# A change to a kernel

A Trainium2 kernel in raw Bass. Each change is traced through the code before it is run; then its result is given, and at the end why.

## The inputs

From the reference program:

~~~python
kernel_name = 'mk_seq_postln_d1_jaxref_r4_5884d6'
~~~

The reference program's inputs, by name, type and shape:

~~~text
L0_attn_x: float32 [4, 2048, 256]
L0_attn_W_in: float32 [256, 1024]
L0_attn_conv_w: float32 [512, 4]
L0_attn_conv_b: float32 [512]
L0_attn_W_x: float32 [512, 48]
L0_attn_W_dt: float32 [16, 512]
L0_attn_b_dt: float32 [512]
L0_attn_A_log: float32 [512, 16]
L0_attn_D: float32 [512]
L0_attn_W_out: float32 [512, 256]
L0_ffn_w_gate: int32 [768, 256]
L0_ffn_w_up: int32 [768, 256]
L0_ffn_w_down: int32 [256, 768]
~~~

## The kernel

This version passes the check below. Parts that the changes do not touch are left out, as marked.

~~~python
from contextlib import ExitStack
import concourse.bass as bass
from concourse import mybir
F32 = mybir.dt.float32
I32 = mybir.dt.int32
ALU = mybir.AluOpType
ACT = mybir.ActivationFunctionType
P = 128
T = 512
TT = T // P
KCONV = 4
HALO = KCONV - 1
LN_EPS = 1e-5
W_SCALE = 1.0 / 127.0
EXP_SET = "natural_log_exp_and_others"
SILU_SET = "silu_and_others"
FILL_AT = {"xin0": (0, 0), "xin1": (1, 2), "yt0": (4,), "yt1": (5,), "yt2": (6,), "xin2": (6, 7), "yt3": (7,),
           "xin3": (8, 8), "conv0": (9, 10, 10, 11), "conv1": (12, 12, 13, 14), "o0": (14, 14, 15, 15),
           "o1": (15, 16, 16, 16), "o2": (16, 17, 17, 17), "o3": (18, 18, 18, 18), "conv2": (19, 19, 20, 21),
           "conv3": (21, 22, 23, 23), "x1t0": (24,), "x1t1": (24,), "res0": (24, 25), "gate0": (26, 26),
           "gate1": (27, 28), "gate2": (28, 29), "gate3": (30, 30), "gate4": (31, 32), "gate5": (32, 33),
           "res1": (34, 34), "res2": (35, 36), "dtb": (36, 37, 38, 38), "res3": (39, 40), "ct": (40, 40, 40, 41),
           "dt0": (41,), "up0": (42, 42), "up1": (43, 44), "up2": (44, 45), "dt1": (46,), "up3": (46, 47),
           "up4": (48, 48), "up5": (49, 50), "dt2": (50,), "down0": (51, 51, 51, 52, 52, 52), "dt3": (53,),
           "down1": (53, 53, 54, 54, 54, 55), "down2": (55, 55, 55, 56, 56, 56), "down3": (57, 57, 57, 57, 58, 58)}
FILLS = list(FILL_AT)
FRONT = ("xin", "conv", "res", "dtb", "ct", "dt")
F_FILLS = [name for name in FILLS if name.rstrip("0123456789") in FRONT]
K_FILLS = [name for name in FILLS if name not in F_FILLS]
NF, NK = len(F_FILLS), len(K_FILLS)
F_AT = {name: n for n, name in enumerate(F_FILLS)}
K_AT = {name: n for n, name in enumerate(K_FILLS)}
FILL_BANKS, HT_BANKS = 3, 3
TURN_AT = (0, 0, 1, 2)
ACT_LAG, DVE_LAG, POOL_LAG = 3, 1, 5
def filled(names, beat, lag):
    return [name for name in names if FILL_AT[name][-1] == beat - lag]
STATS1 = FILL_AT["o3"][-1] + DVE_LAG
RSTD1, SHIFT1, NORM1 = STATS1 + ACT_LAG, STATS1 + 2, STATS1 + 2 + ACT_LAG
STATS2 = FILL_AT["down3"][-1] + DVE_LAG
RSTD2, SHIFT2, NORM2 = STATS2 + 1, STATS2 + 2, STATS2 + 3
SILU_U = FILL_AT["conv3"][-1] + ACT_LAG
SILU_G = FILL_AT["gate5"][-1] + ACT_LAG
SILU_Z = FILL_AT["res3"][-1] + ACT_LAG
AHEAD = 4
SILUS = sorted((SILU_U, SILU_Z, SILU_G))
DT_LAG = 3
GATE_Y = [FILL_AT[f"yt{m}"][-1] + DVE_LAG + POOL_LAG for m in range(4)]
TIMES_U = [min(60 + m, FILL_AT[f"dt{m}"][-1] + DT_LAG + POOL_LAG) for m in range(4)]
assert NORM2 < 64 and all(b - a > AHEAD + 1 for a, b in zip(SILUS, SILUS[1:]))
assert max(FILL_AT[f"dt{m}"][-1] for m in range(4)) + DT_LAG < 64
def mamba_swiglu(nc, x, x_t, w_in, conv_w, conv_b, w_x, w_dt, b_dt, a_log, d_skip, w_out, w_gate_t, w_up_t,
                 w_down_t, out):
    rows, DM = x.shape
    DI = w_out.shape[0]
    NS = a_log.shape[1]
    R = w_dt.shape[0]
    HID = w_down_t.shape[0]
    SEQ = 2048
    NCH = rows // T
    PER_SEQ = SEQ // T
    KK, DB, HB = DM // P, DI // P, HID // P
    NH = NS * DB
    NHT = NS * TT
    PIECE = 2
    NB = NS // PIECE
    assert NH == NHT and DB == TT == 4 and KK == 2 and HB == 6 and NS == 16 and R == 16
    DBU = 4
# ... lines 69 to 71 left out
    b_rows = nc.dram_tensor("b_rows", [NS, T], F32, kind="Internal").ap()
    with ExitStack() as ctx:
        def sb(name, shape, dt=F32):
            return ctx.enter_context(nc.sbuf_tensor(name, shape, dt))
        def bank(name):
            return ctx.enter_context(nc.psum_tensor(name, [P, T], F32))
        def sem(name):
            return ctx.enter_context(nc.semaphore(name))
        win_s = sb("win_s", [P, KK, 2 * DI])
        wx_s = sb("wx_s", [P, DB, 48])
        wc_s = sb("wc_s", [P, DB, NS])
        wdt_s = sb("wdt_s", [R + 1, DI])
        wout_s = sb("wout_s", [P, DB, DM])
        wg_s = sb("wg_s", [P, KK, HID])
        wu_s = sb("wu_s", [P, KK, HID])
        wd_s = sb("wd_s", [P, HB, DM])
        convw_s = sb("convw_s", [P, DB, KCONV])
        convb_s = sb("convb_s", [P, DB])
        a_s = sb("a_s", [P, DB, NS])
        d_s = sb("d_s", [P, DB])
        diag = sb("diag", [P, DB, KCONV, P])
# ... lines 93 to 98 left out
        delta = sb("delta", [P, 2, DB, T])
        du = sb("du", [P, 2, DB, T])
        xd = sb("xd", [48, T])
        ct = sb("ct", [P, 2, TT, NS])
        brep = sb("brep", [P, 2, PIECE, T])
        dbu = sb("dbu", [P, DBU, T])
        da_ahead = sb("da_ahead", [P, AHEAD, T])
        h = sb("h", [P, 2, DB, T])
        carry = sb("carry", [P, 2, NS, DB])
        acc = sb("acc", [P, 2, TT, DI])
        kb = sb("kb", [P, HB, T])
        xr = sb("xr", [P, 2, TT, DM])
        x1t = sb("x1t", [P, KK, T])
        bn = sb("bn", [P, TT, 6])
        mean_gap, mean2, sq = sb("mean_gap", [P, TT]), sb("mean2", [P, TT]), sb("sq", [P, TT])
        rstd = sb("rstd", [P, TT])
        nmr = sb("nmr", [P, TT])
        da = [bank(f"da{n}") for n in range(2)]
        ht = [bank(f"ht{n}") for n in range(HT_BANKS)]
        fill_banks = [bank(f"fill{n}") for n in range(FILL_BANKS)]
        win_loaded, conv_loaded, w_loaded = sem("win_loaded"), sem("conv_loaded"), sem("w_loaded")
        ident_zero, ident_ready, tiles_set = sem("ident_zero"), sem("ident_ready"), sem("tiles_set")
        diag_ready, a_exp, a_ready, w_ready = sem("diag_ready"), sem("a_exp"), sem("a_ready"), sem("w_ready")
        da_ready, dbu_ready, h_ready = sem("da_ready"), sem("dbu_ready"), sem("h_ready")
        ht_ready, acc_done = sem("ht_ready"), sem("acc_done")
        carry_saved, carry_reset = sem("carry_saved"), sem("carry_reset")
        xt_loaded, fp_ready, xin_ready = sem("xt_loaded"), sem("fp_ready"), sem("xin_ready")
        res_raw, conv_raw, u_ready, z_ready = sem("res_raw"), sem("conv_raw"), sem("u_ready"), sem("z_ready")
        xd_ready, ct_ready, softplus_step = sem("xd_ready"), sem("ct_ready"), sem("softplus_step")
        delta_ready, du_ready, b_written = sem("delta_ready"), sem("du_ready"), sem("b_written")
        b_loaded = [sem(f"b_loaded{n}") for n in range(2)]
        xr_loaded = [sem(f"xr_loaded{n}") for n in range(2)]
        kp_ready, skip_done = sem("kp_ready"), sem("skip_done")
        y_ready, res1_done, x1t_ready = sem("y_ready"), sem("res1_done"), sem("x1t_ready")
        gate_raw, gate_ready, hid_ready = sem("gate_raw"), sem("gate_ready"), sem("hid_ready")
        res2_done, bn_done, stats_ready = sem("res2_done"), sem("bn_done"), sem("stats_ready")
        stats_step = sem("stats_step")
        rstd_step, nmr_ready, x1_ready = sem("rstd_step"), sem("nmr_ready"), sem("x1_ready")
        o_ready, out_stored = sem("o_ready"), sem("out_stored")
        block = ctx.enter_context(nc.Block())
        def after(eng, semaphore, value):
            if not isinstance(value, int) or value > 0:
                eng.wait_ge(semaphore, value)
        def fill_bank(name):
            return fill_banks[FILLS.index(name) % FILL_BANKS]
        def ahead(beat):
            for start in SILUS:
                if start < beat <= start + AHEAD:
                    return beat - start - 1
            return None
        def steps(eng, step):
            step(0, 0, None)
            with eng.Fori(0, (NCH - 2) // 2) as j:
                step(2 * j + 1, 1, j)
                step(2 * j + 2, 0, j)
            step(NCH - 1, 1, None)
        @block.sync
        def _(sp):
            def load_xt(token):
                sp.dma_start(xt_s[:, :, :], xt_v[:, :, bass.ds(token, T)]).then_inc(xt_loaded, 16)
            def tokens(flat, start):
                return flat[bass.ds(start, T * DM)].rearrange("(t p d) -> p t d", p=P, t=TT)
            def load_x(c, par):
                sp.dma_start(xr[:, par, :, :], tokens(x_flat, c * (T * DM))).then_inc(xr_loaded[par], 16)
            def write_b(c):
                for half in range(2):
                    after(sp, b_loaded[half], 8 * NB * c)
                after(sp, xd_ready, 2 * c + 2)
                sp.dma_start(b_rows, xd[32:32 + NS, :]).then_inc(b_written, 16)
            def spread_b(c, p, later=0):
                if p == 0:
                    after(sp, b_written, c * 16 + 16 * (later + 1))
                else:
                    after(sp, dbu_ready, c * NH + (later * NH + (p - 1) * PIECE * DB))
                sp.dma_start(brep[:, p % 2, :, :],
                             b_rows[p * PIECE:(p + 1) * PIECE, :].partition_broadcast(P)).then_inc(b_loaded[p % 2], 16)
# ... lines 175 to 178 left out
            w_x_v = w_x.rearrange("(m p) n -> p m n", p=P)
            sp.dma_start(wx_s[:, :, 0:R], w_x_v[:, :, 0:R]).then_inc(w_loaded, 16)
            sp.dma_start(wx_s[:, :, 32:32 + NS], w_x_v[:, :, R:R + NS]).then_inc(w_loaded, 16)
            sp.dma_start(wc_s[:, :, :], w_x_v[:, :, R + NS:R + 2 * NS]).then_inc(w_loaded, 16)
            sp.dma_start(wdt_s[0:R, :], w_dt).then_inc(w_loaded, 16)
            sp.dma_start(wdt_s[R:R + 1, :], b_dt.rearrange("(a n) -> a n", a=1)).then_inc(w_loaded, 16)
            sp.dma_start(a_s[:, :, :], a_log.rearrange("(m p) n -> p m n", p=P)).then_inc(w_loaded, 16)
            sp.dma_start(d_s[:, :], d_skip).then_inc(w_loaded, 16)
            sp.dma_start(wout_s[:, :, :], w_out.rearrange("(m p) n -> p m n", p=P)).then_inc(w_loaded, 16)
            for tile, w in ((wg_s, w_gate_t), (wu_s, w_up_t), (wd_s, w_down_t)):
                sp.dma_start(tile[:, :, :].bitcast(I32), w.rearrange("(k p) n -> p k n", p=P)).then_inc(w_loaded, 16)
            load_x(0, 0)
            load_x(1, 1)
            after(sp, fp_ready, F_AT["res3"] + 1)
            load_xt(T)
            write_b(0)
            spread_b(0, 0)
            spread_b(0, 1)
            def step(i, par, j):
                first, last = [isinstance(i, int) and i == c for c in (0, NCH - 1)]
                for p in range(2, NB):
                    spread_b(i, p)
                if not last:
                    write_b(i + 1)
                    after(sp, dbu_ready, i * NH + (NB - 1) * PIECE * DB)
                    load_xt((i + 2) % NCH * T)
                    spread_b(i, 0, 1)
                    spread_b(i, 1, 1)
                if not first:
                    sp.wait_ge(o_ready, TT * i)
                    sp.dma_start(tokens(out_flat, (i - 1) * (T * DM)), xr[:, 1 - par, :, :]).then_inc(out_stored, 16)
                if not first and not last:
                    sp.wait_ge(out_stored, 16 * i)
                    load_x(i + 1, 1 - par)
            steps(sp, step)
            after(sp, o_ready, TT * NCH)
            sp.dma_start(tokens(out_flat, (NCH - 1) * T * DM), xr[:, (NCH - 1) % 2, :, :]).then_inc(out_stored, 16)
            sp.wait_ge(xt_loaded, 16 * (NCH + 1))
            sp.wait_ge(out_stored, 16 * NCH)
            sp.wait_ge(b_written, 16 * NCH)
        @block.tensor
        def _(pe):
            taken = {}
            for m in range(4):
                taken[f"xin{m}"] = (xin_ready, DB + 1, m + 2)
                taken[f"conv{m}"] = (conv_raw, DB, m + 1)
                taken[f"res{m}"] = (res_raw, DB, m + 1)
                taken[f"dt{m}"] = (delta_ready, DB, m + 1)
                taken[f"yt{m}"] = (skip_done, DB, m + 1)
                taken[f"o{m}"] = (res1_done, TT, m + 1)
                taken[f"down{m}"] = (res2_done, TT, TT + m + 1)
            taken["dtb"] = (xd_ready, 2, 2)
            taken["ct"] = (ct_ready, 1, 1)
            for k in range(KK):
                taken[f"x1t{k}"] = (x1t_ready, KK, k + 1)
            for m in range(HB):
                taken[f"gate{m}"] = (gate_raw, HB, m + 1)
                taken[f"up{m}"] = (hid_ready, HB, m + 1)
            def wait_bank(i, name):
                n, back_by, seen = FILLS.index(name), 0, False
                while True:
                    n -= FILL_BANKS
                    if n < 0:
                        n = max(k for k in range(len(FILLS)) if (k - n) % FILL_BANKS == 0)
                        back_by += 1
                        if isinstance(i, int) and i - back_by < -1:
                            return
                    front = FILLS[n] in F_FILLS
                    later = (1 if front else -1) - back_by
                    if isinstance(i, int) and not 0 <= i + later < NCH or not front and seen:
                        continue
                    s, per, count = taken[FILLS[n]]
                    pe.wait_ge(s, i * per + (later * per + count))
                    if front or not back_by:
                        return
                    seen = True
            def in_proj(c, name, m, k):
                if k == 0:
                    pe.wait_ge(xt_loaded, 16 * (c + 1))
                    wait_bank(c - 1, name)
                mm = nc.tensor.matmul(fill_bank(name)[:, :], win_s[:, k, m * P:(m + 1) * P], xt_s[:, k, :],
                                      start=(k == 0), stop=(k == KK - 1))
                if k == KK - 1:
                    mm.then_inc(fp_ready, 1)
            def conv(c, name, m, k):
                if k == 0:
                    pe.wait_ge(xin_ready, c * (DB + 1) + m + 2)
                    wait_bank(c - 1, name)
                mm = nc.tensor.matmul(fill_bank(name)[:, :], diag[:, m, k, :], xin[:, m, k:k + T],
                                      start=(k == 0), stop=(k == KCONV - 1))
                if k == KCONV - 1:
                    mm.then_inc(fp_ready, 1)
            def dt_b(c, par, m):
                if m == 0:
                    pe.wait_ge(u_ready, c + 1)
                    wait_bank(c - 1, "dtb")
                mm = nc.tensor.matmul(fill_bank("dtb")[0:48, :], wx_s[:, m, :], u[:, par, m, :],
                                      start=(m == 0), stop=(m == DB - 1))
                if m == DB - 1:
                    mm.then_inc(fp_ready, 1)
            def c_rows(c, par, t):
                if t == 0:
                    wait_bank(c - 1, "ct")
                for m in range(DB):
                    mm = nc.tensor.matmul(fill_bank("ct")[:, t * NS:(t + 1) * NS], u[:, par, m, t * P:(t + 1) * P],
                                          wc_s[:, m, :], start=(m == 0), stop=(m == DB - 1))
                if t == TT - 1:
                    mm.then_inc(fp_ready, 1)
            def dt_proj(c, name, m):
                pe.wait_ge(xd_ready, 2 * c + 1)
                wait_bank(c - 1, name)
                nc.tensor.matmul(fill_bank(name)[:, :], wdt_s[:, m * P:(m + 1) * P], xd[0:R + 1, :],
                                 start=True, stop=True).then_inc(fp_ready, 1)
            def turn_sum(c, name, par, m):
                pe.wait_ge(acc_done, (c + 1) * NHT)
                wait_bank(c + 1, name)
                for t in range(TT):
                    mm = nc.tensor.transpose(fill_bank(name)[:, t * P:(t + 1) * P],
                                             acc[:, par, t, m * P:(m + 1) * P], ident[:, :])
                mm.then_inc(kp_ready, 1)
            def out_proj(c, name, t, m):
                if m == 0:
                    pe.wait_ge(y_ready, (c + 1) * DB)
                    wait_bank(c + 1, name)
                mm = nc.tensor.matmul(fill_bank(name)[:, 0:DM], kb[:, m, t * P:(t + 1) * P], wout_s[:, m, :],
                                      start=(m == 0), stop=(m == DB - 1))
                if m == DB - 1:
                    mm.then_inc(kp_ready, 1)
            def turn_x1(c, name, par, k):
                pe.wait_ge(x1_ready, (c + 1) * TT)
                wait_bank(c + 1, name)
                for t in range(TT):
                    mm = nc.tensor.transpose(fill_bank(name)[:, t * P:(t + 1) * P],
                                             xr[:, par, t, k * P:(k + 1) * P], ident[:, :])
                mm.then_inc(kp_ready, 1)
            def hidden(c, name, w, n, k):
                if k == 0:
                    pe.wait_ge(x1t_ready, (c + 1) * KK)
                    wait_bank(c + 1, name)
                mm = nc.tensor.matmul(fill_bank(name)[:, :], w[:, k, n * P:(n + 1) * P], x1t[:, k, :],
                                      start=(k == 0), stop=(k == KK - 1))
                if k == KK - 1:
                    mm.then_inc(kp_ready, 1)
            def down(c, name, t, n):
                if n == 0:
                    pe.wait_ge(hid_ready, (c + 1) * HB)
                    wait_bank(c + 1, name)
                mm = nc.tensor.matmul(fill_bank(name)[:, 0:DM], kb[:, n, t * P:(t + 1) * P], wd_s[:, n, :],
                                      start=(n == 0), stop=(n == HB - 1))
                if n == HB - 1:
                    mm.then_inc(kp_ready, 1)
            def fill(i, par, beat, front, back):
                for name, beats in FILL_AT.items():
                    if not (front if name in F_FILLS else back):
# ... lines 333 to 361 left out
            def turn(i, q):
                n, t = q // TT, q % TT
                pe.wait_ge(h_ready, i * NH + (n + 1) * DB)
                after(pe, acc_done, i * NHT + ht_before(q) + 1)
                for m in range(DB):
                    mm = nc.tensor.transpose(ht[q % HT_BANKS][:, m * P:(m + 1) * P],
                                             h[:, n % 2, m, t * P:(t + 1) * P], ident[:, :])
                mm.then_inc(ht_ready, 1)
            def ht_before(q):
                return q - HT_BANKS if q >= HT_BANKS else max(p for p in range(NHT) if (p - q) % HT_BANKS == 0) - NHT
            def turns(i, beat):
                n = beat // TT - 1
                for t in range(TT):
                    if TURN_AT[t] == beat % TT:
                        turn(i - 1 if n < 0 else i, (NS - 1 if n < 0 else n) * TT + t)
# ... lines 377 to 382 left out
            def step(i, par, j):
                first, last = [isinstance(i, int) and i == c for c in (0, NCH - 1)]
                for beat in range(NH):
                    if not first or beat >= DB:
                        turns(i, beat)
                    fill(i, 1 - par, beat, not last, not first)
# ... lines 389 to 394 left out
        def _(act):
            def copy(dst, src):
                return nc.scalar.activation(dst, src, ACT.Copy)
            def front(c, par, beat, j):
                if beat == 0:
                    start = T + HALO * (j % 2) if j is not None and par == 0 else T
                    after(act, xin_ready, c * (DB + 1))
                    copy(xin[:, :, 0:HALO], xin[:, :, bass.ds(start, HALO)]).then_inc(xin_ready, 1)
                for name in filled(F_FILLS, beat, ACT_LAG):
                    m = int(name[-1]) if name[-1].isdigit() else 0
                    b = fill_bank(name)
                    act.wait_ge(fp_ready, c * NF + F_AT[name] + 1)
                    if name[:3] == "xin":
                        act.wait_ge(xin_ready, c * (DB + 1) + 1)
                        copy(xin[:, m, HALO:HALO + T], b[:, :]).then_inc(xin_ready, 1)
                    elif name[:3] == "res":
                        after(act, y_ready, (c - 2) * DB + m + 1)
                        copy(z[:, par, m, :], b[:, :]).then_inc(res_raw, 1)
                    elif name[:4] == "conv":
                        after(act, skip_done, (c - 2) * DB + m + 1)
                        nc.scalar.activation(u[:, par, m, :], b[:, :], ACT.Identity,
                                             bias=convb_s[:, m:m + 1]).then_inc(conv_raw, 1)
                    elif name == "dtb":
                        after(act, b_written, 16 * c)
                        copy(xd[0:R, :], b[0:R, :]).then_inc(xd_ready, 1)
                        copy(xd[32:32 + NS, :], b[32:32 + NS, :]).then_inc(xd_ready, 1)
                    elif name == "ct":
                        copy(ct[:, par, :, :], b[:, 0:TT * NS].rearrange("p (t n) -> p t n", n=NS))\
                            .then_inc(ct_ready, 1)
                    else:
                        d = delta[:, par, m, :]
                        done = (c * DB + m) * 3
                        nc.scalar.activation(d, b[:, :], ACT.Abs).then_inc(softplus_step, 1)
                        act.wait_ge(softplus_step, done + 1)
                        nc.scalar.activation(d, d, ACT.Exp, scale=-1.0).then_inc(softplus_step, 1)
                        act.wait_ge(softplus_step, done + 2)
                        nc.scalar.activation(d, d, ACT.Ln, bias=1.0).then_inc(softplus_step, 1)
            def silu_u(c, par):
                nc.scalar.preload_act_table_set(SILU_SET)
                act.wait_ge(conv_raw, (c + 1) * DB)
                nc.scalar.activation(u[:, par, :, :], u[:, par, :, :], ACT.Silu).then_inc(u_ready, 1)
                nc.scalar.preload_act_table_set(EXP_SET)
            def silu_g(c):
                nc.scalar.preload_act_table_set(SILU_SET)
                act.wait_ge(gate_raw, (c + 1) * HB)
                nc.scalar.activation(kb[:, :, :], kb[:, :, :], ACT.Silu).then_inc(gate_ready, 1)
                nc.scalar.preload_act_table_set(EXP_SET)
            def silu_z(c, par):
                nc.scalar.preload_act_table_set(SILU_SET)
                act.wait_ge(res_raw, (c + 1) * DB)
                nc.scalar.activation(z[:, par, :, :], z[:, par, :, :], ACT.Silu).then_inc(z_ready, 1)
                nc.scalar.preload_act_table_set(EXP_SET)
            def reciprocal_std(c, which):
                if which:
                    act.wait_ge(x1_ready, TT * (c + 1))
                elif isinstance(c, int):
                    after(act, o_ready, TT * c)
                act.wait_ge(stats_ready, 2 * c + which + 1)
                nc.scalar.activation(rstd[:, :], sq[:, :], ACT.Ln, bias=eps_s[:, 0:1], scale=1.0 / DM).then_inc(rstd_step, 1)
                act.wait_ge(rstd_step, 2 * (2 * c + which) + 1)
                nc.scalar.activation(rstd[:, :], rstd[:, :], ACT.Exp, scale=-0.5).then_inc(rstd_step, 1)
            def normalise(c, par, which, done):
                act.wait_ge(nmr_ready, 2 * c + which + 1)
                for t in range(TT):
                    nc.scalar.activation(xr[:, par, t, :], xr[:, par, t, :], ACT.Identity, bias=nmr[:, t:t + 1],
                                         scale=rstd[:, t:t + 1]).then_inc(done, 1)
            def back(c, par, beat):
                for name in filled(K_FILLS, beat, ACT_LAG):
                    n = int(name[-1])
                    b = fill_bank(name)
                    if name[:3] == "x1t":
                        act.wait_ge(kp_ready, c * NK + K_AT[name] + 1)
                        copy(x1t[:, n, :], b[:, :]).then_inc(x1t_ready, 1)
                    elif name[:4] == "gate":
                        act.wait_ge(kp_ready, c * NK + K_AT[name] + 1)
                        copy(kb[:, n, :], b[:, :]).then_inc(gate_raw, 1)
                for which, (rstd_at, norm_at, done) in enumerate(((RSTD1, NORM1, x1_ready), (RSTD2, NORM2, o_ready))):
                    if beat == rstd_at:
                        reciprocal_std(c, which)
                    if beat == norm_at:
                        normalise(c, par, which, done)
            def exp(i, par, beat):
                n, m = beat // DB, beat % DB
                if n == 0:
                    act.wait_ge(delta_ready, i * DB + m + 1)
                slot = ahead(beat)
                if slot is None:
# ... lines 482 to 491 left out
            nc.scalar.preload_act_table_set(EXP_SET)
            act.wait_ge(w_loaded, 16 * 11)
            nc.scalar.activation(a_s[:, :, :], a_s[:, :, :], ACT.Exp).then_inc(a_exp, 1)
            act.wait_ge(conv_loaded, 32)
            act.wait_ge(tiles_set, 5)
            for beat in range(NH):
                front(0, 0, beat, None)
                if beat == SILU_U:
                    silu_u(0, 0)
                if beat == SILU_Z:
                    silu_z(0, 0)
            act.wait_ge(a_ready, 1)
            def step(i, par, j):
                first, last = [isinstance(i, int) and i == c for c in (0, NCH - 1)]
                for beat in range(NH):
                    if ahead(beat) is None:
                        exp(i, par, beat)
                    if not first:
                        back(i - 1, 1 - par, beat)
                    if not last:
                        front(i + 1, 1 - par, beat, j)
                    if beat in SILUS:
                        for b in range(beat + 1, beat + 1 + AHEAD):
                            exp(i, par, b)
                    if beat == SILU_U and not last:
                        silu_u(i + 1, 1 - par)
                    if beat == SILU_Z and not last:
                        silu_z(i + 1, 1 - par)
                    if beat == SILU_G and not first:
                        silu_g(i - 1)
# ... lines 522 to 527 left out
        def _(pool):
            nc.gpsimd.memset(ident[:, :], 0.0).then_inc(ident_zero, 1)
            pool.wait_ge(ident_zero, 1)
            nc.gpsimd.affine_select(out=ident[:, :], in_=ident[:, :], compare_op=ALU.not_equal, fill=1.0, base=0,
                                    pattern=[[-1, P]], channel_multiplier=1).then_inc(ident_ready, 1)
            def times_u(c, par, m):
                if m == 0:
                    pool.wait_ge(u_ready, c + 1)
                pool.wait_ge(delta_ready, c * DB + m + 1)
                nc.gpsimd.tensor_tensor(du[:, par, m, :], delta[:, par, m, :], u[:, par, m, :], ALU.mult)\
                    .then_inc(du_ready, 1)
            def gate_y(c, par, m):
                if m == 0:
                    pool.wait_ge(z_ready, c + 1)
                pool.wait_ge(skip_done, c * DB + m + 1)
                nc.gpsimd.tensor_tensor(kb[:, m, :], kb[:, m, :], z[:, par, m, :], ALU.mult).then_inc(y_ready, 1)
            def times_b(i, par, beat):
                n, m = beat // DB, beat % DB
                if n == 0:
                    pool.wait_ge(du_ready, i * DB + m + 1)
                if n % PIECE == 0 and m == 0:
                    piece = n // PIECE
                    pool.wait_ge(b_loaded[piece % 2], 8 * NB * i + 16 * (piece // 2 + 1))
                after(pool, h_ready, i * NH + beat + 1 - DBU)
                nc.gpsimd.tensor_tensor(dbu[:, beat % DBU, :], du[:, par, m, :],
                                        brep[:, n // PIECE % 2, n % PIECE, :], ALU.mult).then_inc(dbu_ready, 1)
            for m in range(DB):
                times_u(0, 0, m)
            def step(i, par, j):
                first, last = [isinstance(i, int) and i == c for c in (0, NCH - 1)]
                for beat in range(NH):
                    times_b(i, par, beat)
                    if not first and beat in GATE_Y:
                        gate_y(i - 1, 1 - par, GATE_Y.index(beat))
                    if not last and beat in TIMES_U:
                        times_u(i + 1, 1 - par, TIMES_U.index(beat))
            steps(pool, step)
            for m in range(DB):
                gate_y(NCH - 1, (NCH - 1) % 2, m)
        @block.vector
        def _(dve):
            def front(c, par, beat):
                for name in filled(F_FILLS, beat, DT_LAG):
                    if name[:2] == "dt" and name != "dtb":
                        n, m = F_AT[name], int(name[-1])
                        dve.wait_ge(fp_ready, c * NF + n + 1)
                        dve.wait_ge(softplus_step, (c * DB + m + 1) * 3)
                        d = delta[:, par, m, :]
                        nc.vector.scalar_tensor_tensor(out=d, in0=fill_bank(name)[:, :], scalar=0.0, in1=d, op0=ALU.max,
                                                       op1=ALU.add).then_inc(delta_ready, 1)
            def residual(c, par, name, done):
                n, t = K_AT[name], int(name[-1])
                dve.wait_ge(kp_ready, c * NK + n + 1)
                nc.vector.tensor_tensor(xr[:, par, t, :], fill_bank(name)[:, 0:DM], xr[:, par, t, :], ALU.add)\
                    .then_inc(done, 1)
            def statistics(c, par, which, done):
                if which:
                    dve.wait_ge(nmr_ready, 2 * c + 1)
                for t in range(TT):
                    dve.wait_ge(done, (c + which) * TT + t + 1)
                    nc.vector.bn_stats(bn[:, t, :], xr[:, par, t, :]).then_inc(bn_done, 1)
                base = 4 * (2 * c + which)
                dve.wait_ge(bn_done, base + TT)
                nc.vector.tensor_tensor(mean_gap[:, :], bn[:, :, 1], bn[:, :, 4], ALU.subtract).then_inc(stats_step, 1)
                nc.vector.tensor_tensor(mean2[:, :], bn[:, :, 1], bn[:, :, 4], ALU.add).then_inc(stats_step, 1)
                nc.vector.tensor_tensor(sq[:, :], bn[:, :, 2], bn[:, :, 5], ALU.add).then_inc(stats_step, 1)
                dve.wait_ge(stats_step, base + 1)
                nc.vector.scalar_tensor_tensor(out=mean_gap[:, :], in0=mean_gap[:, :], scalar=DM / 4.0,
                                               in1=mean_gap[:, :], op0=ALU.mult, op1=ALU.mult).then_inc(stats_step, 1)
                dve.wait_ge(stats_step, base + 4)
                nc.vector.tensor_tensor(sq[:, :], sq[:, :], mean_gap[:, :], ALU.add).then_inc(stats_ready, 1)
            def shift(c, which):
                dve.wait_ge(rstd_step, 2 * (2 * c + which + 1))
                nc.vector.scalar_tensor_tensor(out=nmr[:, :], in0=mean2[:, :], scalar=-0.5, in1=rstd[:, :],
                                               op0=ALU.mult, op1=ALU.mult).then_inc(nmr_ready, 1)
            def back(c, par, beat):
                for name in filled(K_FILLS, beat, DVE_LAG):
                    n, m = K_AT[name], int(name[-1])
                    if name[:2] == "yt":
                        dve.wait_ge(kp_ready, c * NK + n + 1)
                        nc.vector.scalar_tensor_tensor(out=kb[:, m, :], in0=u[:, par, m, :], scalar=d_s[:, m:m + 1],
                                                       in1=fill_bank(name)[:, :], op0=ALU.mult, op1=ALU.add)\
                            .then_inc(skip_done, 1)
                    elif name[:2] == "up":
                        dve.wait_ge(gate_ready, c + 1)
                        dve.wait_ge(kp_ready, c * NK + n + 1)
                        nc.vector.tensor_tensor(kb[:, m, :], fill_bank(name)[:, :], kb[:, m, :], ALU.mult)\
                            .then_inc(hid_ready, 1)
                    elif name[0] == "o":
                        if m == 0:
                            dve.wait_ge(xr_loaded[par], 8 * (c - par) + 16)
                        residual(c, par, name, res1_done)
                    elif name[:4] == "down":
                        residual(c, par, name, res2_done)
                if beat == STATS1:
                    statistics(c, par, 0, res1_done)
                if beat == SHIFT1:
                    shift(c, 0)
                if beat == STATS2:
                    statistics(c, par, 1, res2_done)
                if beat == SHIFT2:
                    shift(c, 1)
            def scan(i, beat):
                n, m = beat // DB, beat % DB
                slot = ahead(beat)
                dve.wait_ge(da_ready, i * NH + beat + 1)
                dve.wait_ge(dbu_ready, i * NH + beat + 1)
                after(dve, ht_ready, i * NHT + (n - 1) * TT)
                after(dve, carry_saved, i * NS + n - 1)
                nc.vector.tensor_tensor_scan(h[:, n % 2, m, :], da[beat % 2][:, :] if slot is None
                                             else da_ahead[:, slot, :], dbu[:, beat % DBU, :],
                                             carry[:, 1, n, m:m + 1], ALU.mult, ALU.add).then_inc(h_ready, 1)
            def save_carry(i, n):
                dve.wait_ge(h_ready, i * NH + (n + 1) * DB)
                nc.vector.tensor_copy(carry[:, 1, n, :], h[:, n % 2, :, T - 1]).then_inc(carry_saved, 1)
            def sum_states(i, par, q):
                n, t = q // TT, q % TT
                g = i * NHT + q
                dve.wait_ge(ht_ready, g + 1)
                c_col = ct[:, par, t, n:n + 1]
                if n == 0:
                    dve.wait_ge(ct_ready, i + 1)
                    ins = nc.vector.tensor_scalar(acc[:, par, t, :], ht[q % HT_BANKS][:, :], c_col, None, ALU.mult)
                else:
                    dve.wait_ge(acc_done, g + 1 - TT)
                    ins = nc.vector.scalar_tensor_tensor(out=acc[:, par, t, :], in0=ht[q % HT_BANKS][:, :], scalar=c_col,
                                                         in1=acc[:, par, t, :], op0=ALU.mult, op1=ALU.add)
                ins.then_inc(acc_done, 1)
            nc.vector.memset(carry[:, :, :, :], 0.0).then_inc(tiles_set, 1)
            nc.vector.memset(xin[:, :, T:T + 2 * HALO], 0.0).then_inc(tiles_set, 1)
            nc.vector.memset(xd[0:32, :], 1.0).then_inc(tiles_set, 1)
            nc.vector.memset(wx_s[:, :, R:32], 0.0).then_inc(tiles_set, 1)
            nc.vector.memset(eps_s[:, :], LN_EPS).then_inc(tiles_set, 1)
            nc.vector.memset(bn[:, :, :], 0.0).then_inc(res2_done, TT)
            dve.wait_ge(res2_done, TT)
            dve.wait_ge(tiles_set, 5)
            dve.wait_ge(ident_ready, 1)
            dve.wait_ge(conv_loaded, 32)
            for m in range(DB):
                for k in range(KCONV):
                    nc.vector.tensor_scalar(diag[:, m, k, :], ident[:, :], convw_s[:, m, k:k + 1], None, ALU.mult)\
                        .then_inc(diag_ready, 1)
            dve.wait_ge(w_loaded, 16 * 11)
            for w in (wg_s, wu_s, wd_s):
                nc.vector.tensor_scalar(w[:, :, :], w[:, :, :].bitcast(I32), W_SCALE, None, ALU.mult)\
                    .then_inc(w_ready, 1)
            dve.wait_ge(a_exp, 1)
            nc.vector.tensor_scalar(a_s[:, :, :], a_s[:, :, :], -1.0, None, ALU.mult).then_inc(a_ready, 1)
            for beat in range(NH):
                front(0, 0, beat)
            def step(i, par, j):
                first = isinstance(i, int) and i == 0
                if not first:
                    save_carry(i - 1, NS - 1)
                if j is not None and par == 0:
                    dve.wait_ge(carry_saved, i * NS)
                    nc.vector.tensor_copy(carry[:, 1, :, :], carry[:, bass.ds((j + 1) % 2, 1), :, :])\
                        .then_inc(carry_reset, 1)
                    dve.wait_ge(carry_reset, j + 1)
                for beat in range(NH):
                    scan(i, beat)
                    if beat >= DB and beat % DB == 1:
                        save_carry(i, beat // DB - 1)
                    if beat > DB:
                        sum_states(i, par, beat - DB - 1)
                    elif not first:
                        sum_states(i - 1, 1 - par, NHT - DB - 1 + beat)
                    if not first:
                        back(i - 1, 1 - par, beat)
                    if not isinstance(i, int) or i < NCH - 1:
                        front(i + 1, 1 - par, beat)
            steps(dve, step)
            for q in range(NHT - DB - 1, NHT):
                sum_states(NCH - 1, (NCH - 1) % 2, q)
            for beat in range(NH):
                back(NCH - 1, (NCH - 1) % 2, beat)
def kernel(L0_attn_x, L0_attn_W_in, L0_attn_conv_w, L0_attn_conv_b, L0_attn_W_x, L0_attn_W_dt, L0_attn_b_dt,
# ... lines 705 to 721 left out
    args = [nc.dram_tensor(name, a.shape, mb.dt.from_np(a.dtype), kind="ExternalInput").ap()
            for name, a in arrays.items()]
    out = nc.dram_tensor("out", rows.shape, mb.dt.from_np(rows.dtype), kind="ExternalOutput").ap()
# ... lines 725 to 728 left out
~~~

## The check

Each version is built for the chip and then run in the instruction-level simulator with its race detector on. The run must end, and the outputs must be finite and agree with the reference within bounds. A version can fail by a data race, a semaphore race, a deadlock, NaN or inf, wrong values, a read of memory that it has not written, or a refusal by the build. The simulator fills memory that was never written with NaN and refuses most reads of bytes that still belong to an earlier tile.

## Change 1, to the kernel above

~~~diff
--- before.py
+++ after.py
@@ -2,6 +2,7 @@
 import concourse.bass as bass
 from concourse import mybir
 F32 = mybir.dt.float32
+F32R = mybir.dt.float32r
 I32 = mybir.dt.int32
 ALU = mybir.AluOpType
 ACT = mybir.ActivationFunctionType
@@ -12,17 +13,18 @@
 HALO = KCONV - 1
 LN_EPS = 1e-5
 W_SCALE = 1.0 / 127.0
+HIGH_BITS = -4096
 EXP_SET = "natural_log_exp_and_others"
 SILU_SET = "silu_and_others"
-FILL_AT = {"xin0": (0, 0), "xin1": (1, 2), "yt0": (4,), "yt1": (5,), "yt2": (6,), "xin2": (6, 7), "yt3": (7,),
-           "xin3": (8, 8), "conv0": (9, 10, 10, 11), "conv1": (12, 12, 13, 14), "o0": (14, 14, 15, 15),
-           "o1": (15, 16, 16, 16), "o2": (16, 17, 17, 17), "o3": (18, 18, 18, 18), "conv2": (19, 19, 20, 21),
-           "conv3": (21, 22, 23, 23), "x1t0": (24,), "x1t1": (24,), "res0": (24, 25), "gate0": (26, 26),
-           "gate1": (27, 28), "gate2": (28, 29), "gate3": (30, 30), "gate4": (31, 32), "gate5": (32, 33),
-           "res1": (34, 34), "res2": (35, 36), "dtb": (36, 37, 38, 38), "res3": (39, 40), "ct": (40, 40, 40, 41),
-           "dt0": (41,), "up0": (42, 42), "up1": (43, 44), "up2": (44, 45), "dt1": (46,), "up3": (46, 47),
-           "up4": (48, 48), "up5": (49, 50), "dt2": (50,), "down0": (51, 51, 51, 52, 52, 52), "dt3": (53,),
-           "down1": (53, 53, 54, 54, 54, 55), "down2": (55, 55, 55, 56, 56, 56), "down3": (57, 57, 57, 57, 58, 58)}
+FILL_AT = {"xin0": (0, 1), "xin1": (1, 2), "yt0": (4,), "yt1": (5,), "yt2": (6,), "xin2": (6, 7), "yt3": (8,),
+           "xin3": (8, 9), "conv0": (10, 10, 11, 12), "conv1": (13, 13, 14, 15), "o0": (15, 16, 16, 16),
+           "o1": (17, 17, 18, 18), "o2": (18, 19, 19, 19), "o3": (20, 20, 21, 21), "conv2": (21, 22, 23, 24),
+           "conv3": (24, 25, 26, 27), "x1t0": (27,), "x1t1": (28,), "res0": (28, 29), "res1": (30, 30),
+           "res2": (31, 32), "gate0": (32, 33), "gate1": (33, 34), "gate2": (34, 34), "gate3": (35, 35),
+           "gate4": (36, 36), "gate5": (37, 37), "dtb": (38, 38, 39, 40), "res3": (41, 41), "ct": (42, 42, 42, 42),
+           "dt0": (43,), "up0": (43, 44), "up1": (44, 45), "up2": (45, 45), "dt1": (46,), "up3": (47, 47),
+           "up4": (47, 48), "up5": (48, 49), "dt2": (49,), "down0": (50, 50, 51, 51, 51, 52), "dt3": (52,),
+           "down1": (53, 53, 54, 54, 54, 55), "down2": (55, 55, 56, 56, 56, 57), "down3": (57, 58, 58, 58, 59, 59)}
 FILLS = list(FILL_AT)
 FRONT = ("xin", "conv", "res", "dtb", "ct", "dt")
 F_FILLS = [name for name in FILLS if name.rstrip("0123456789") in FRONT]
@@ -37,18 +39,18 @@
     return [name for name in names if FILL_AT[name][-1] == beat - lag]
 STATS1 = FILL_AT["o3"][-1] + DVE_LAG
 RSTD1, SHIFT1, NORM1 = STATS1 + ACT_LAG, STATS1 + 2, STATS1 + 2 + ACT_LAG
+HIGH_AT = [FILL_AT[f"x1t{k}"][-1] + DVE_LAG + ACT_LAG for k in range(2)]
 STATS2 = FILL_AT["down3"][-1] + DVE_LAG
 RSTD2, SHIFT2, NORM2 = STATS2 + 1, STATS2 + 2, STATS2 + 3
 SILU_U = FILL_AT["conv3"][-1] + ACT_LAG
 SILU_G = FILL_AT["gate5"][-1] + ACT_LAG
-SILU_Z = FILL_AT["res3"][-1] + ACT_LAG
 AHEAD = 4
+SILU_Z = max(FILL_AT["res3"][-1] + ACT_LAG, SILU_G + AHEAD + 2)
 SILUS = sorted((SILU_U, SILU_Z, SILU_G))
 DT_LAG = 3
 GATE_Y = [FILL_AT[f"yt{m}"][-1] + DVE_LAG + POOL_LAG for m in range(4)]
 TIMES_U = [min(60 + m, FILL_AT[f"dt{m}"][-1] + DT_LAG + POOL_LAG) for m in range(4)]
 assert NORM2 < 64 and all(b - a > AHEAD + 1 for a, b in zip(SILUS, SILUS[1:]))
-assert max(FILL_AT[f"dt{m}"][-1] for m in range(4)) + DT_LAG < 64
 def mamba_swiglu(nc, x, x_t, w_in, conv_w, conv_b, w_x, w_dt, b_dt, a_log, d_skip, w_out, w_gate_t, w_up_t,
                  w_down_t, out):
     rows, DM = x.shape
@@ -82,8 +84,8 @@
         wc_s = sb("wc_s", [P, DB, NS])
         wdt_s = sb("wdt_s", [R + 1, DI])
         wout_s = sb("wout_s", [P, DB, DM])
-        wg_s = sb("wg_s", [P, KK, HID])
-        wu_s = sb("wu_s", [P, KK, HID])
+        wg_s = sb("wg_s", [P, KK, HID], F32R)
+        wu_s = sb("wu_s", [P, KK, HID], F32R)
         wd_s = sb("wd_s", [P, HB, DM])
         convw_s = sb("convw_s", [P, DB, KCONV])
         convb_s = sb("convb_s", [P, DB])
@@ -108,7 +110,7 @@
         acc = sb("acc", [P, 2, TT, DI])
         kb = sb("kb", [P, HB, T])
         xr = sb("xr", [P, 2, TT, DM])
-        x1t = sb("x1t", [P, KK, T])
+        x1t = sb("x1t", [P, 2, KK, T], F32R)
         bn = sb("bn", [P, TT, 6])
         mean_gap, mean2, sq = sb("mean_gap", [P, TT]), sb("mean2", [P, TT]), sb("sq", [P, TT])
         rstd = sb("rstd", [P, TT])
@@ -125,17 +127,21 @@
         xt_loaded, fp_ready, xin_ready = sem("xt_loaded"), sem("fp_ready"), sem("xin_ready")
         res_raw, conv_raw, u_ready, z_ready = sem("res_raw"), sem("conv_raw"), sem("u_ready"), sem("z_ready")
         xd_ready, ct_ready, softplus_step = sem("xd_ready"), sem("ct_ready"), sem("softplus_step")
+        relu_ready = sem("relu_ready")
         delta_ready, du_ready, b_written = sem("delta_ready"), sem("du_ready"), sem("b_written")
         b_loaded = [sem(f"b_loaded{n}") for n in range(2)]
         xr_loaded = [sem(f"xr_loaded{n}") for n in range(2)]
         kp_ready, skip_done = sem("kp_ready"), sem("skip_done")
-        y_ready, res1_done, x1t_ready = sem("y_ready"), sem("res1_done"), sem("x1t_ready")
+        y_ready, res1_done = sem("y_ready"), sem("res1_done")
+        high_cut, high_ready, low_ready = sem("high_cut"), sem("high_ready"), sem("low_ready")
         gate_raw, gate_ready, hid_ready = sem("gate_raw"), sem("gate_ready"), sem("hid_ready")
         res2_done, bn_done, stats_ready = sem("res2_done"), sem("bn_done"), sem("stats_ready")
         stats_step = sem("stats_step")
         rstd_step, nmr_ready, x1_ready = sem("rstd_step"), sem("nmr_ready"), sem("x1_ready")
         o_ready, out_stored = sem("o_ready"), sem("out_stored")
         block = ctx.enter_context(nc.Block())
+        def integers(n):
+            return acc[:, n, :, :].rearrange("p t d -> p (t d)")[:, 0:KK * HID].rearrange("p (k n) -> p k n", k=KK)
         def after(eng, semaphore, value):
             if not isinstance(value, int) or value > 0:
                 eng.wait_ge(semaphore, value)
@@ -185,8 +191,8 @@
             sp.dma_start(a_s[:, :, :], a_log.rearrange("(m p) n -> p m n", p=P)).then_inc(w_loaded, 16)
             sp.dma_start(d_s[:, :], d_skip).then_inc(w_loaded, 16)
             sp.dma_start(wout_s[:, :, :], w_out.rearrange("(m p) n -> p m n", p=P)).then_inc(w_loaded, 16)
-            for tile, w in ((wg_s, w_gate_t), (wu_s, w_up_t), (wd_s, w_down_t)):
-                sp.dma_start(tile[:, :, :].bitcast(I32), w.rearrange("(k p) n -> p k n", p=P)).then_inc(w_loaded, 16)
+            for tile, w in ((integers(0), w_gate_t), (integers(1), w_up_t), (wd_s[:, :, :], w_down_t)):
+                sp.dma_start(tile.bitcast(I32), w.rearrange("(k p) n -> p k n", p=P)).then_inc(w_loaded, 16)
             load_x(0, 0)
             load_x(1, 1)
             after(sp, fp_ready, F_AT["res3"] + 1)
@@ -223,14 +229,14 @@
                 taken[f"xin{m}"] = (xin_ready, DB + 1, m + 2)
                 taken[f"conv{m}"] = (conv_raw, DB, m + 1)
                 taken[f"res{m}"] = (res_raw, DB, m + 1)
-                taken[f"dt{m}"] = (delta_ready, DB, m + 1)
+                taken[f"dt{m}"] = (softplus_step, 3 * DB, 3 * m + 1)
                 taken[f"yt{m}"] = (skip_done, DB, m + 1)
                 taken[f"o{m}"] = (res1_done, TT, m + 1)
                 taken[f"down{m}"] = (res2_done, TT, TT + m + 1)
             taken["dtb"] = (xd_ready, 2, 2)
             taken["ct"] = (ct_ready, 1, 1)
             for k in range(KK):
-                taken[f"x1t{k}"] = (x1t_ready, KK, k + 1)
+                taken[f"x1t{k}"] = (low_ready, KK, k + 1)
             for m in range(HB):
                 taken[f"gate{m}"] = (gate_raw, HB, m + 1)
                 taken[f"up{m}"] = (hid_ready, HB, m + 1)
@@ -313,10 +319,12 @@
                 mm.then_inc(kp_ready, 1)
             def hidden(c, name, w, n, k):
                 if k == 0:
-                    pe.wait_ge(x1t_ready, (c + 1) * KK)
+                    pe.wait_ge(high_ready, (c + 1) * KK)
+                    pe.wait_ge(low_ready, (c + 1) * KK)
                     wait_bank(c + 1, name)
-                mm = nc.tensor.matmul(fill_bank(name)[:, :], w[:, k, n * P:(n + 1) * P], x1t[:, k, :],
-                                      start=(k == 0), stop=(k == KK - 1))
+                for half in range(2):
+                    mm = nc.tensor.matmul(fill_bank(name)[:, :], w[:, k, n * P:(n + 1) * P], x1t[:, half, k, :],
+                                          start=(k == 0 and half == 0), stop=(k == KK - 1 and half == 1))
                 if k == KK - 1:
                     mm.then_inc(kp_ready, 1)
             def down(c, name, t, n):
@@ -424,6 +432,7 @@
                     else:
                         d = delta[:, par, m, :]
                         done = (c * DB + m) * 3
+                        nc.scalar.activation(du[:, par, m, :], b[:, :], ACT.Relu).then_inc(relu_ready, 1)
                         nc.scalar.activation(d, b[:, :], ACT.Abs).then_inc(softplus_step, 1)
                         act.wait_ge(softplus_step, done + 1)
                         nc.scalar.activation(d, d, ACT.Exp, scale=-1.0).then_inc(softplus_step, 1)
@@ -462,12 +471,13 @@
                 for name in filled(K_FILLS, beat, ACT_LAG):
                     n = int(name[-1])
                     b = fill_bank(name)
-                    if name[:3] == "x1t":
+                    if name[:4] == "gate":
                         act.wait_ge(kp_ready, c * NK + K_AT[name] + 1)
-                        copy(x1t[:, n, :], b[:, :]).then_inc(x1t_ready, 1)
-                    elif name[:4] == "gate":
-                        act.wait_ge(kp_ready, c * NK + K_AT[name] + 1)
-                        copy(kb[:, n, :], b[:, :]).then_inc(gate_raw, 1)
+                        nc.scalar.activation(kb[:, n, :], b[:, :], ACT.Copy, scale=W_SCALE).then_inc(gate_raw, 1)
+                for k in range(KK):
+                    if beat == HIGH_AT[k]:
+                        act.wait_ge(high_cut, c * KK + k + 1)
+                        copy(x1t[:, 0, k, :], kb[:, HB - KK + k, :]).then_inc(high_ready, 1)
                 for which, (rstd_at, norm_at, done) in enumerate(((RSTD1, NORM1, x1_ready), (RSTD2, NORM2, o_ready))):
                     if beat == rstd_at:
                         reciprocal_std(c, which)
@@ -533,6 +543,10 @@
             def times_u(c, par, m):
                 if m == 0:
                     pool.wait_ge(u_ready, c + 1)
+                d = delta[:, par, m, :]
+                pool.wait_ge(relu_ready, c * DB + m + 1)
+                pool.wait_ge(softplus_step, (c * DB + m + 1) * 3)
+                nc.gpsimd.tensor_tensor(d, d, du[:, par, m, :], ALU.add).then_inc(delta_ready, 1)
                 pool.wait_ge(delta_ready, c * DB + m + 1)
                 nc.gpsimd.tensor_tensor(du[:, par, m, :], delta[:, par, m, :], u[:, par, m, :], ALU.mult)\
                     .then_inc(du_ready, 1)
@@ -566,15 +580,6 @@
                 gate_y(NCH - 1, (NCH - 1) % 2, m)
         @block.vector
         def _(dve):
-            def front(c, par, beat):
-                for name in filled(F_FILLS, beat, DT_LAG):
-                    if name[:2] == "dt" and name != "dtb":
-                        n, m = F_AT[name], int(name[-1])
-                        dve.wait_ge(fp_ready, c * NF + n + 1)
-                        dve.wait_ge(softplus_step, (c * DB + m + 1) * 3)
-                        d = delta[:, par, m, :]
-                        nc.vector.scalar_tensor_tensor(out=d, in0=fill_bank(name)[:, :], scalar=0.0, in1=d, op0=ALU.max,
-                                                       op1=ALU.add).then_inc(delta_ready, 1)
             def residual(c, par, name, done):
                 n, t = K_AT[name], int(name[-1])
                 dve.wait_ge(kp_ready, c * NK + n + 1)
@@ -611,8 +616,16 @@
                     elif name[:2] == "up":
                         dve.wait_ge(gate_ready, c + 1)
                         dve.wait_ge(kp_ready, c * NK + n + 1)
-                        nc.vector.tensor_tensor(kb[:, m, :], fill_bank(name)[:, :], kb[:, m, :], ALU.mult)\
+                        nc.vector.scalar_tensor_tensor(out=kb[:, m, :], in0=fill_bank(name)[:, :], scalar=W_SCALE,
+                                                       in1=kb[:, m, :], op0=ALU.mult, op1=ALU.mult)\
                             .then_inc(hid_ready, 1)
+                    elif name[:3] == "x1t":
+                        dve.wait_ge(kp_ready, c * NK + n + 1)
+                        high, bits = kb[:, HB - KK + m, :], fill_bank(name)
+                        nc.vector.tensor_scalar(high.bitcast(I32), bits[:, :].bitcast(I32), HIGH_BITS, None,
+                                                ALU.bitwise_and).then_inc(high_cut, 1)
+                        dve.wait_ge(high_cut, c * KK + m + 1)
+                        nc.vector.tensor_tensor(x1t[:, 1, m, :], bits[:, :], high, ALU.subtract).then_inc(low_ready, 1)
                     elif name[0] == "o":
                         if m == 0:
                             dve.wait_ge(xr_loaded[par], 8 * (c - par) + 16)
@@ -668,13 +681,12 @@
                     nc.vector.tensor_scalar(diag[:, m, k, :], ident[:, :], convw_s[:, m, k:k + 1], None, ALU.mult)\
                         .then_inc(diag_ready, 1)
             dve.wait_ge(w_loaded, 16 * 11)
-            for w in (wg_s, wu_s, wd_s):
-                nc.vector.tensor_scalar(w[:, :, :], w[:, :, :].bitcast(I32), W_SCALE, None, ALU.mult)\
-                    .then_inc(w_ready, 1)
+            for n, w in enumerate((wg_s, wu_s)):
+                nc.vector.tensor_copy(w[:, :, :], integers(n).bitcast(I32)).then_inc(w_ready, 1)
+            nc.vector.tensor_scalar(wd_s[:, :, :], wd_s[:, :, :].bitcast(I32), W_SCALE, None, ALU.mult)\
+                .then_inc(w_ready, 1)
             dve.wait_ge(a_exp, 1)
             nc.vector.tensor_scalar(a_s[:, :, :], a_s[:, :, :], -1.0, None, ALU.mult).then_inc(a_ready, 1)
-            for beat in range(NH):
-                front(0, 0, beat)
             def step(i, par, j):
                 first = isinstance(i, int) and i == 0
                 if not first:
@@ -694,8 +706,6 @@
                         sum_states(i - 1, 1 - par, NHT - DB - 1 + beat)
                     if not first:
                         back(i - 1, 1 - par, beat)
-                    if not isinstance(i, int) or i < NCH - 1:
-                        front(i + 1, 1 - par, beat)
             steps(dve, step)
             for q in range(NHT - DB - 1, NHT):
                 sum_states(NCH - 1, (NCH - 1) % 2, q)
~~~

### Trace

1. The hunks, in order.
   - `F32R` and `HIGH_BITS = -4096` are new constants. `FILL_AT` gets new beats and a new order, with 44 fills over three banks.
   - `HIGH_AT` is new. `SILU_Z` is now a max. The assert on the dt beats goes.
   - `wg_s` and `wu_s` become F32R. `x1t` becomes F32R with two halves, 4096 B more.
   - Semaphores `relu_ready`, `high_cut`, `high_ready` and `low_ready` arrive and `x1t_ready` goes. `integers(n)` views `acc`.
   - SP loads the gate and up integers into `acc`.
   - PE: `taken` changes for dt and x1t, and `hidden` runs two halves.
   - ACT: Relu into `du`, gate copy with `W_SCALE`, high copy at `HIGH_AT`.
   - Pool: `times_u` first adds `du` into `delta`.
   - DVE: `front` goes, up is scaled, x1t is split through `kb[4..5]`, and two `tensor_copy` calls fill the F32R weights.

2. Which constants result? x1t ends at 27 and 28, so `HIGH_AT` = 31, 32. STATS1 = 22, SHIFT1 = 24, RSTD1 = 25, NORM1 = 27. STATS2 = 60, RSTD2 = 61, SHIFT2 = 62, NORM2 = 63, below 64. SILU_U = 30, SILU_G = 40, SILU_Z = max(44, 46) = 46. The gaps 10 and 6 both exceed 5, so the assert holds. TIMES_U = 51, 54, 57, 60, all distinct, so `index` finds each m. GATE_Y = 10, 11, 12, 14.

3. Do the counted semaphores still match index order? End beats in list order are 1, 2, 4, 5, 6, 7, 8, 9, 12, 15, 16, 18, 19, 21, 24, 27, 27, 28, 29, 30, 32, 33, 34, 34, 35, 36, 37, 40, 41, 42, 43, 44, 45, 45, 46, 47, 48, 49, 49, 52, 52, 55, 57, 59. They never fall, so `fp_ready` and `kp_ready` rise in the order of `F_AT` and `K_AT`. Tuple lengths stay right: conv 4, o 4, down 6, gate and up 2.

4. Can a bank wait close a cycle? Fill n starts on the bank of n-3, which ACT frees at its end beat e plus 3, DVE at e plus 1.
   - Among the tight cases: res0 (18) starts at 28 against conv3 ending at 27, freed by ACT at 30. gate2 (23) starts at 34 against res2 at 32, freed at 35. up0 starts at 43 against res3 at 41, freed at 44. up1 starts at 44 against ct at 42, freed at 45. up2 starts at 45 against dt0 at 43, freed at 46.
   - ACT beat 30 needs at most an exp tied to scan 28. Scan 28 (n=7) needs `ht_ready` 24, turned by PE by beat 26. DVE work before it needs fills ended by beat 26.
   - In general ACT at e+3 reaches back to PE beat e or earlier, and every start is at or after e. The remaining pairs satisfy this, down3 at 57 on dt3 ended at 52 among them.
   - The slot waits of `exp` are left out, and so is `fill`.

5. Cross-engine waits of the x1 path: PE x1t0 at 27 waits for `x1_ready` from ACT 27, which waits for `nmr_ready` from DVE 24, which waits for ACT 25. Each exp there depends on a scan two beats back. DVE splits x1t0 at 28 and x1t1 at 29. ACT copies high at 31 and 32, and exps 31 to 34 were issued at beat 30. PE gate0 at 32 waits for ACT 32 through both `high_ready` and the res0 bank. ACT 32 needs only DVE 29, PE 29 and Pool's `gate_y` at beat 10. No cycle.

6. Is `kb[4..5]` free for the high bits? Chunk c-1's down matmuls read all six slots. DVE has since passed down3's `kp_ready` wait in `residual`, so those reads are over. yt uses slots 0 to 3 only. gate4 overwrites slot 4 on ACT at 39, after `kp_ready` of a matmul that waited for `high_ready` and `low_ready`, so both readers have finished.

7. Is the x1t bank released too early? `low_ready` fires on the subtract, and DVE waited for `high_cut` before it, so both PSUM reads precede the release. Overwriting both `x1t` halves follows `kp_ready` of the next chunk's x1t transpose. PE issues that after the previous up5, and the Trainium skill's TensorE page says MATMULs complete in program order.

8. Relu into `du`: who still reads those bytes? Chunk c is written at step c-1, from beat 46. Pool's `times_b(c-2, ...)` read that half. Each of its products was consumed by a scan waiting for `dbu_ready`, and ACT's da reuse must follow later `h_ready` counts. The exact exp wait is among the left-out lines, but two da banks cannot be recycled without such a wait. Pool reads `du` after waiting for `relu_ready` c*4+m+1. It overwrites `du` only after waiting for `delta_ready`, which its own add raises.

9. Is the dt bank released before Relu ends? `taken` waits for `softplus_step` 12c+3m+1, which is Abs. Relu is ahead of it on ACT, and the skill's PSUM page describes ScalarE's queue as strict FIFO. Neither completion order on ACT nor the detector's view is spelled out further. `statistics` relies on the same kind of order on DVE: `base + 4` includes three independent increments. A small doubt remains.

10. The removed DVE `front` was the only incrementer of `delta_ready`; Pool's add now is, once per (c, m). ACT's exp waits for i*4+m+1. The adds for chunk c come at Pool beats 51 to 60 of step c-1, before ACT enters step c. For chunk 0 the Pool prologue needs only ACT's prologue. Values: relu(v) + ln(1+exp(-|v|)) is softplus. Relu is in the exp set by the skill's ScalarE page.

11. `acc` as staging: 2*768 = 1536 elements fit in 4*512 = 2048. DVE waits for `w_loaded` 176, and eleven loads still raise it. The copies precede any `sum_states` write on the same engine, with many waits between. `w_ready` still totals 3.

12. Operands: both matmul operands of gate and up are F32R, and each tile is written by a compute instruction with F32R output. The integer weights are small and were scaled by 1/127 before; the scale now sits once on gate, before Silu, and once on up. `-4096` clears 12 low mantissa bits, and x minus high is exact in fp32. Accumulation starts only at k=0, half 0. A bitwise immediate is a raw pattern by the skill's DVE operands page; whether the builder encodes a negative int so is not printed.

13. SBUF per partition. Weights through `wd_s`: 8192+768+256+2048+4096+6144*3 = 33792. convw, convb, a, d: 352. diag 8192. delta, du 32768. xd, ct 2560. brep, dbu, da_ahead 24576. h 16384, carry 512, acc 16384, kb 12288, xr 8192, x1t 8192, bn and the small ones 176. Sum 164368. The left-out tiles, sized from use: ident 512, xt_s 4096, xin 8288, u and z 32768, eps 4, giving 210036. Against about 208 KiB that leaves about 2,800 B, enough for small padding.

14. `xt_s` reuse: `load_xt` waits for dbu beat 55, hence scan 51, hence `ht_ready` 44, turned in PE beats 44 to 46. res3 ends at 41, so its reads are over.

15. No fault is found. The riskiest access is ACT's Relu write into `du`, closed towards its reader by `pool.wait_ge(relu_ready, c * DB + m + 1)` and against old readers by the scan chain. Lesser doubts are the integer immediate, the narrow SBUF margin and the Abs-only release. The forecast is a pass.

Verdict before the run: it passes the check (chance of passing: 82 in 100).

### Result

The version passed the check.

## Why change 1 passed

A near version deadlocked:

~~~text
DeadlockException: Deadlock detected!
simulate(): machine quiescent with 16 timeline(s) still parked — deadlock:
  Core 0: DVE waits for PE, PE waits for DVE.
  The program has branches, so an instruction said to be still to come may never run.
  Core 0: DVE is stuck at I-6969 (TensorScalarPtr, kernel.py:623): kp_ready (Sem134) is 18 and must be >= 19. PE I-907 (Matmult, kernel.py:302) adds 1 on each pass of its loop, and PE is stuck in that loop at I-1477; 103 more instructions would add to it.
  Core 0: PE is stuck at I-1477 (Matmult, kernel.py:326): delta_ready (Sem127) is 8 and must be >= 9. DVE I-6982 (TensorScalarPtr, kernel.py:585) would add 1, but co
~~~

From that version to this one (the hunks that bear on the fault; 3 others are left out):

~~~diff
--- before.py
+++ after.py
@@ -230,5 +230,5 @@
                 taken[f"conv{m}"] = (conv_raw, DB, m + 1)
                 taken[f"res{m}"] = (res_raw, DB, m + 1)
-                taken[f"dt{m}"] = (delta_ready, DB, m + 1)
+                taken[f"dt{m}"] = (softplus_step, 3 * DB, 3 * m + 1)
                 taken[f"yt{m}"] = (skip_done, DB, m + 1)
                 taken[f"o{m}"] = (res1_done, TT, m + 1)
@@ -433,4 +433,5 @@
                         d = delta[:, par, m, :]
                         done = (c * DB + m) * 3
+                        nc.scalar.activation(du[:, par, m, :], b[:, :], ACT.Relu).then_inc(relu_ready, 1)
                         nc.scalar.activation(d, b[:, :], ACT.Abs).then_inc(softplus_step, 1)
                         act.wait_ge(softplus_step, done + 1)
@@ -543,4 +544,8 @@
                 if m == 0:
                     pool.wait_ge(u_ready, c + 1)
+                d = delta[:, par, m, :]
+                pool.wait_ge(relu_ready, c * DB + m + 1)
+                pool.wait_ge(softplus_step, (c * DB + m + 1) * 3)
+                nc.gpsimd.tensor_tensor(d, d, du[:, par, m, :], ALU.add).then_inc(delta_ready, 1)
                 pool.wait_ge(delta_ready, c * DB + m + 1)
                 nc.gpsimd.tensor_tensor(du[:, par, m, :], delta[:, par, m, :], u[:, par, m, :], ALU.mult)\
@@ -576,13 +581,4 @@
         @block.vector
         def _(dve):
-            def front(c, par, beat):
-                for name in filled(F_FILLS, beat, DT_LAG):
-                    if name[:2] == "dt" and name != "dtb":
-                        n, m = F_AT[name], int(name[-1])
-                        dve.wait_ge(fp_ready, c * NF + n + 1)
-                        dve.wait_ge(softplus_step, (c * DB + m + 1) * 3)
-                        d = delta[:, par, m, :]
-                        nc.vector.scalar_tensor_tensor(out=d, in0=fill_bank(name)[:, :], scalar=0.0, in1=d, op0=ALU.max,
-                                                       op1=ALU.add).then_inc(delta_ready, 1)
             def residual(c, par, name, done):
                 n, t = K_AT[name], int(name[-1])
@@ -713,6 +707,4 @@
                     if not first:
                         back(i - 1, 1 - par, beat)
-                    if not isinstance(i, int) or i < NCH - 1:
-                        front(i + 1, 1 - par, beat)
             steps(dve, step)
             for q in range(NHT - DB - 1, NHT):
~~~

The weakest place is the dt0 bank. up2 is fill 33 and dt0 fill 30, so they share one of three banks. `wait_bank` holds up2 until dt0 is released.

In the near version the release was `delta_ready`, raised by DVE's `front` at beat 43 + 3 = 46. In that beat DVE runs `back` first, and `back` handles up2, ended at 45, after waiting for its `kp_ready`. The message fits exactly. `kp_ready` 19 is chunk 0's up2 (`K_AT` 18). `delta_ready` 9 is chunk 2's dt0. PE is stuck in `hidden`, and DVE's own later I-6982 would add the missing increment. The rule, from the code and message, is that an in-order engine cannot reach an increment standing behind a wait that needs it.

Here `taken[f"dt{m}"] = (softplus_step, 3 * DB, 3 * m + 1)` makes ACT's Abs the release. ACT's beat 46 does not need DVE's up2 product; its exp order is partly left out. Relu, issued before Abs on that FIFO engine, saves max(v, 0) in `du`, so nobody reads the bank later. Pool's add raises `delta_ready` from SBUF alone, and DVE's `front` is gone.

On a chip. No chip run of this version is shown, and a pass in the simulator leaves that open.

The trace in hindsight. The forecast was right. Step 4 decided it: it lists "up2 starts at 45 against dt0 at 43, freed at 46" and shows that a release by ACT at e+3 closes no cycle. Steps 9 and 10 supply the new releaser and the new source of `delta_ready`. Step 9 is false in "`statistics` relies on the same kind of order on DVE: `base + 4`": `base + 4` needs all four increments of that call and so no order; the wait that leans on order is `base + 1`, which any of three increments could meet. The pass settles, for the checker, the Abs-only release, the integer immediate and the SBUF margin. Steps 4, 5 and 8 rest partly on the left-out exp lines, and step 13 on inferred sizes.

To carry over. When fills share banks in rotation, find for each fill the engine and the place in its beat that releases the bank's previous fill, and check that this engine does not first wait for the new fill. If the release moves to another engine, check that every read of the bank precedes it.
